# A change to a kernel

A Trainium2 kernel in raw Bass. Each change is traced through the code before it is run; then its result is given, and at the end why.

## The inputs

From the reference program:

~~~python
kernel_name = 'mk_gnn_ffn_d2_gnn_r8_9b8248'
~~~

The reference program's inputs, by name, type and shape:

~~~text
x: float32 [6250, 256]
src: int32 [100000]
dst: int32 [100000]
edge_attr_128: float32 [100000, 128]
L0_gnn_W: float32 [256, 8, 32]
L0_gnn_att_src: float32 [8, 32]
L0_gnn_att_dst: float32 [8, 32]
L0_gnn_bias: float32 [256]
L0_ffn_gamma: float32 [256]
L0_ffn_beta: float32 [256]
L0_ffn_Wr: float32 [256, 8]
L0_ffn_br: float32 [8]
L0_ffn_W1: float32 [8, 256, 512]
L0_ffn_b1: float32 [8, 512]
L0_ffn_W2: float32 [8, 512, 256]
L0_ffn_b2: float32 [8, 256]
L1_gnn_W_edge: float32 [128, 256]
L1_gnn_b_edge: float32 [256]
L1_gnn_W1: float32 [256, 256]
L1_gnn_b1: float32 [256]
L1_gnn_W2: float32 [256, 256]
L1_gnn_b2: float32 [256]
L1_gnn_eps: float32 []
L1_gnn_gamma: float32 [256]
L1_gnn_beta: float32 [256]
L1_ffn_router_w1: float32 [256, 128]
L1_ffn_router_b1: float32 [128]
L1_ffn_router_w2: float32 [128, 6]
L1_ffn_router_b2: float32 [6]
L1_ffn_expert_w1: float32 [6, 256, 256]
L1_ffn_expert_b1: float32 [6, 256]
L1_ffn_expert_w2: float32 [6, 256, 256]
L1_ffn_expert_b2: float32 [6, 256]
L1_ffn_expert_w3: float32 [6, 256, 256]
L1_ffn_expert_b3: float32 [6, 256]
~~~

## The kernel

This version passes the check below. Parts that the changes do not touch are left out, as marked.

~~~python
import concourse.bass as bass
from concourse import mybir
from contextlib import ExitStack
fp32 = mybir.dt.float32
bf16 = mybir.dt.bfloat16
i32 = mybir.dt.int32
i16 = mybir.dt.int16
u32 = mybir.dt.uint32
ALU = mybir.AluOpType
ACT = mybir.ActivationFunctionType
AX = mybir.AxisListType
P = 128
N = 6250
D = 256
KD = D // P
E = 100000
HEADS = 8
HD = D // HEADS
# ... lines 19 to 22 left out
NT = -(-N // P)
FULL_T = N // P
TAIL = N - FULL_T * P
CB = 8
EB = CB * P
NB = -(-E // EB)
NCH = NB * CB
# ... lines 30 to 35 left out
HC = CB // 2
BQ = P // CB
# ... lines 38 to 46 left out
NA = NT + 1
XW = D + 2
REGION = NT * P + GN
HW = HD + 1
MSG = HEADS * HW
SC = 2 * CB
NS = NCH // SC
SLOTS = 4
# ... lines 55 to 59 left out
def new_semaphore(nc, mem, ctx, name):
    s = ctx.enter_context(nc.semaphore(name))
    mem.used.append(s)
    return s
def gather_semaphore(nc, mem, name):
    return mem.top.enter_context(nc.semaphore(name))
# ... lines 66 to 71 left out
    mem.used = []
def body_pairs(eng, mem, body):
    at = slice(body, body + 1) if isinstance(body, int) else bass.ds(body, 1)
# ... lines 75 to 78 left out
    before = eng.snap(further + body)
    return first, count, before, further
def two_pairs(nc, eng, mem, body):
    at = slice(body, body + 2) if isinstance(body, int) else bass.ds(body, 2)
# ... lines 83 to 90 left out
def phase_front(nc, mem, a):
    WN = MSG + HEADS
    XB, HB_ = 2, 2
    with ExitStack() as ctx:
        sb = lambda n, s, d=fp32: ctx.enter_context(nc.sbuf_tensor(f"fr_{n}", s, d))
        pb = lambda n, s: ctx.enter_context(nc.psum_tensor(f"fr_{n}", s, fp32))
        sem = lambda n: new_semaphore(nc, mem, ctx, f"fr_{n}")
        room = mem.acc[:, :, :].rearrange("p t f -> p (t f)")
# ... lines 99 to 123 left out
        Wh = lambda k: W[:, k, 0:MSG].rearrange("p (h w) -> p h w", w=HW)
# ... lines 125 to 148 left out
        block = ctx.enter_context(nc.Block(no_gpsimd_drain=True))
# ... lines 150 to 180 left out
        def _(sp):
# ... lines 182 to 187 left out
            def store(n):
                s = n % HB_
                sp.wait_ge(h_taken, (n + 1) * RT)
                sp.dma_start(mem.h_table[n * RT * P:(n + 1) * RT * P, :].rearrange("(t p) f -> p t f", p=P),
                             hs[:, s, :, 0:MSG]).then_inc(h_stored[s], 16)
            store(0)
            sp.wait_ge(step, 6)
            sp.dma_start(mem.reset_flat[0:1].unsqueeze(0), first_reset[:, :]).then_inc(stored, 16)
# ... lines 196 to 210 left out
            sp.dma_start(flat[:, :, :], mem.range_flat[:, :].unsqueeze(0)).then_inc(back, 16)
# ... lines 212 to 219 left out
            sp.dma_start(mem.flags[:, :, :].rearrange("o k w -> o (k w)"),
                         mem.flags_flat[:, :].rearrange("k w -> (k w)").unsqueeze(0)).then_inc(flags_in, 16)
# ... lines 222 to 225 left out
        def _(dve):
# ... lines 227 to 253 left out
            def take(n):
# ... lines 255 to 257 left out
                v.tensor_copy(mem.a_node[:, tiles, 0:HEADS],
                              hs[:, s, :, 0:MSG].rearrange("p t (h w) -> p t h w", w=HW)[:, :, :, HD])
                v.tensor_copy(mem.a_node[:, tiles, HEADS:2 * HEADS], hs[:, s, :, MSG:WN]).then_inc(a_taken, 1)
# ... lines 261 to 270 left out
            for k in range(KD):
                for w in range(2):
                    v.tensor_tensor(prod[:, k, w, :].rearrange("p (h d) -> p h d", d=HD), Wh(k)[:, :, 0:HD],
                                    att[:, w, :].rearrange("p (h d) -> p h d", d=HD), ALU.mult).then_inc(prods, 1)
            norms(0)
            dve.wait_ge(prods, 2 * KD)
            for k in range(KD):
                for w, of in enumerate((Wh(k)[:, :, HD], W[:, k, MSG:WN])):
                    v.tensor_reduce(of, prod[:, k, w, :].rearrange("p (h d) -> p h d", d=HD), AX.X, ALU.add).then_inc(w_ready, 1)
# ... lines 280 to 315 left out
            for w, op in ((0, ALU.min), (1, ALU.max)):
                ins = v.tensor_reduce(mm[:, w, :], ps_m[0:CQ, w, :].rearrange("q (b c) -> q b c", c=CB), AX.X, op)
# ... lines 318 to 331 left out
            for h in range(2):
                at = slice(h * HEADS // 2, (h + 1) * HEADS // 2)
                v.tensor_copy(chain_rows[:, 0, at, 1:SC], any_end[:, 0, 0:SC - 1].unsqueeze(1)
                              .to_broadcast([NS, HEADS // 2, SC - 1])).then_inc(ends_step, 1)
                v.tensor_copy(chain_rows[:, 1, at, 1:SC], any_end[:, 1, SC - 1:0:-1].unsqueeze(1)
                              .to_broadcast([NS, HEADS // 2, SC - 1])).then_inc(ends_step, 1)
# ... lines 338 to 352 left out
            batches = lambda t: t[:, :].rearrange("p (b c) -> p b c", c=CB)
# ... lines 354 to 359 left out
            v.tensor_tensor(batches(rel_i), batches(mem.dst_e), base_f[:, 0:NB].unsqueeze(2).to_broadcast([P, NB, CB]),
# ... lines 361 to 367 left out
            v.tensor_scalar(mem.in_next[:, :], past_f[:, 0:NB], p_col, None, ALU.is_gt).then_inc(windowed, 1)
            v.tensor_scalar(mem.in_first[:, :], past_f[:, 0:NB], p_col, None, ALU.is_le).then_inc(windowed, 1)
# ... lines 370 to 446 left out
        def _(act):
            for k in range(KD):
                act.dma_start(Wh(k)[:, :, 0:HD], a["L0_gnn_W"][k * P:(k + 1) * P, :, :]).then_inc(w_in, 16)
# ... lines 450 to 452 left out
            for raw, e in ((raw_src, a["src"]), (raw_dst, a["dst"])):
# ... lines 454 to 456 left out
                act.dma_start(raw[edge_rows:edge_rows + 1, CQ - 1, 0:E % P],
                              e[whole + edge_rows * P:E].unsqueeze(0)).then_inc(loaded, 16)
# ... lines 459 to 462 left out
            act.dma_start(raw_next[edge_rows:edge_rows + 1, CQ - 1, 0:E % P - 1],
                          a["dst"][whole + 1 + edge_rows * P:E].unsqueeze(0)).then_inc(loaded, 16)
# ... lines 465 to 505 left out
def tile_at(tensor, t, w=None):
    if isinstance(t, int):
        return tensor[:, t, :] if w is None else tensor[:, t, 0:w]
    ap = tensor[:, bass.ds(t, 1), :] if w is None else tensor[:, bass.ds(t, 1), 0:w]
    return ap.rearrange("p a f -> p (a f)")
def col(tensor, t):
    return tensor[:, t:t + 1] if isinstance(t, int) else tensor[:, bass.ds(t, 1)]
# ... lines 513 to 520 left out
def cols(tensor, at, n):
    return tensor[:, at:at + n] if isinstance(at, int) else tensor[:, bass.ds(at, n)]
def chunks(tensor, at, n):
    return tensor[:, at:at + n, :] if isinstance(at, int) else tensor[:, bass.ds(at, n), :]
def last_plus(n, b):
    return not isinstance(b, int) or b + n < NB
def gather_rows(pool, mem, msg, landed, k, j):
    c, s = k * SC + j, k % SLOTS
    pool.indirect_dma_start(msg[:, s, j, :], None, mem.h_table[:, :],
                            bass.IndirectOffsetOnAxis(ap=mem.src_idx[:, c:c + 1].bitcast(u32), axis=0)).then_inc(landed[s], 16)
def phase_node_scores(nc, mem, msg, landed):
    with ExitStack() as ctx:
        sb = lambda n, s, d=fp32: ctx.enter_context(nc.sbuf_tensor(f"ns_{n}", s, d))
        sem = lambda n: new_semaphore(nc, mem, ctx, f"ns_{n}")
        both = sb("both", [P, NT, 2 * HEADS])
# ... lines 536 to 545 left out
        ps = ctx.enter_context(nc.psum_tensor("ns_ps", [P, 2 * 512], fp32))
        ps_e = ctx.enter_context(nc.psum_tensor("ns_pse", [P, 512], fp32))
        ps_n = ctx.enter_context(nc.psum_tensor("ns_psn", [P, 512], fp32))
# ... lines 549 to 552 left out
        block = ctx.enter_context(nc.Block(no_gpsimd_drain=True))
# ... lines 554 to 561 left out
        def _(pool):
            for j in range(AHEAD):
                gather_rows(pool, mem, msg, landed, 0, j)
        @block.scalar
        def _(act):
            for t in range(0, NA, RT):
                n = min(RT, NA - t)
                nc.scalar.activation(mem.acc[:, t:t + n, :].rearrange("p t f -> p (t f)"),
                                     mem.zeros[:, 0:1].to_broadcast([P, n * MSG]), ACT.Copy).then_inc(cleared, 1)
            act.wait_ge(cleared, NR + 1)
        @block.vector
        def _(dve):
# ... lines 574 to 576 left out
            def body(b):
                for j in range(CB):
                    c = b * CB + j
                    nc.vector.tensor_copy(ends[:, 0, :], cols(mem.src_idx, c, 1).to_broadcast([P, P])).then_inc(ends_ready, 1)
                    nc.vector.tensor_copy(ends[:, 1, :], cols(mem.dst_e, c, 1).to_broadcast([P, P])).then_inc(ends_ready, 1)
# ... lines 582 to 584 left out
                    with dve.Fori(0, NT) as t:
                        q = c * NT + t
                        dve.wait_ge(ends_taken, 2 * c + 2)
                        nc.vector.tensor_scalar(inside[:, :], end_rows[:, 0, :], col(mem.node_id, t), None,
# ... lines 589 to 592 left out
                    nc.vector.tensor_copy(spread[:, :, :], a_src[:, :].unsqueeze(2).to_broadcast([P, HEADS, P]))\
# ... lines 594 to 596 left out
                    with dve.Fori(0, NT) as t:
                        q = c * NT + t
                        dve.wait_ge(taken, c + 1)
                        nc.vector.tensor_scalar(inside[:, :], end_rows[:, 1, :], col(mem.node_id, t), None,
# ... lines 601 to 604 left out
                        nc.vector.tensor_tensor(cand[:, :, :], rows[:, :, :],
                                                outside[:, :].unsqueeze(1).to_broadcast([P, HEADS, P]), ALU.add).then_inc(step, 1)
# ... lines 607 to 609 left out
                        nc.vector.tensor_tensor(tile_at(best_src, t), tile_at(best_src, t), best[:, :], ALU.max).then_inc(step, 1)
# ... lines 611 to 619 left out
            for k in range(PARTS):
                part = mem.parts[:, 0:NT, k * 2 * HEADS:(k + 1) * 2 * HEADS]
                nc.vector.tensor_copy(part, left).then_inc(split, 1)
                dve.wait_ge(split, 2 * k + 4)
                if k < PARTS - 1:
                    nc.vector.tensor_tensor(rest[:, k, :, :], left, part, ALU.subtract).then_inc(split, 1)
# ... lines 626 to 628 left out
        def _(pe):
            def body(b):
                for j in range(CB):
                    c = b * CB + j
# ... lines 633 to 636 left out
                    with pe.Fori(0, NT) as t:
                        pe.wait_ge(inside_ready, c * NT + t + 1)
                        nc.tensor.matmul(ps_n[:, 0:HEADS], inside[:, :], tile_at(mem.a_node, t)[:, 0:HEADS],
# ... lines 640 to 645 left out
def phase_attention(nc, mem, acc, msg, landed):
    LEAD = 3
    with ExitStack() as ctx:
        sb = lambda n, s, d=fp32: ctx.enter_context(nc.sbuf_tensor(f"at_{n}", s, d))
        sem = lambda n: new_semaphore(nc, mem, ctx, f"at_{n}")
        member = [sb(f"member{k}", [P, CB, P]) for k in range(3)]
        first_t = sb("first_t", [P, 2, EB], bf16)
        more_t = sb("more_t", [P, EB], bf16)
        apart = [sb(f"apart{p}", [P, CB, P], bf16) for p in range(2)]
        dst_row = sb("dst_row", [P, 2, EB], i16)
        zeros = sb("zeros", [P, P], bf16)
        first_parts = sb("first_parts", [P, 2, 2, PT], bf16)
        more_parts = sb("more_parts", [P, 2, PT], bf16)
        resets = sb("resets", [P, 2, 2, P])
        chain_reset = sb("chain_reset", [1, 2, 2 * P])
        of_dst = sb("of_dst", [P, 2, SC, 2 * HEADS])
        score, shift, above = sb("score", [P, HEADS, SC]), sb("shift", [P, HEADS, SC]), sb("above", [P, HEADS, SC])
        run_f, run_b, run_to, run_max = (sb(n, [P, P]) for n in ("run_f", "run_b", "run_to", "run_max"))
# ... lines 664 to 670 stand in the diff
        ps_r = ctx.enter_context(nc.psum_tensor("at_psr", [P, 512], fp32))
        made, taken = sem("made"), sem("taken")
        first_marked, first_spread = sem("first_marked"), sem("first_spread")
        more_marked, more_spread = sem("more_marked"), sem("more_spread")
        first_cut, more_cut = sem("first_cut"), sem("more_cut")
# ... lines 676 to 681 stand in the diff
        more_ready, more_summed, more_out = sem("more_ready"), sem("more_summed"), sem("more_out")
        slot_read = sem("slot_read")
        reset_in = [sem(f"reset_in{s}") for s in range(2)]
# ... lines 685 to 690 stand in the diff
        edge_of = [ps_c[0:1, w * VW + P:(w + 1) * VW] for w in range(2)]
        block = ctx.enter_context(nc.Block(no_gpsimd_drain=True))
        def heads_first(tile, h0):
            return tile[:, :, h0:h0 + HEADS].rearrange("p c h -> p h c")
        def weight_col(s):
            return msg[:, s, :, :].rearrange("p c (h w) -> p h c w", w=HW)[:, :, :, HD]
        def steps(eng, do):
            rounds = (NS - LEAD - 1) // SLOTS
            with eng.Fori(0, rounds) as i:
                for s in range(SLOTS):
                    do(SLOTS * i + s, s, i)
            for k in range(rounds * SLOTS, NS):
                do(k, k % SLOTS, k // SLOTS)
        def later(n, k, s, i):
            return k + n, (s + n) % SLOTS, i + (s + n) // SLOTS
        def has(n, k):
            return not isinstance(k, int) or k + n < NS
# ... lines 708 to 710 left out
        def _(sp):
            for k in range(NS):
# ... lines 713 to 725 left out
                sp.dma_start(chain_reset[:, k % 2, :], mem.chain_flat[k, :].unsqueeze(0)).then_inc(chain_in[k % 2], 16)
        @block.gpsimd
        def _(pool):
            for k in range(NS):
                if k >= SLOTS:
                    pool.wait_ge(slot_read, k - SLOTS + 1)
                for j in range(AHEAD if k == 0 else 0, SC):
                    gather_rows(pool, mem, msg, landed, k, j)
        @block.vector
        def _(dve):
# ... lines 736 to 742 left out
            def mark(dst, b, r):
                return nc.vector.scalar_tensor_tensor(dst[:, :, :], mem.iota_row[:, :].unsqueeze(1).to_broadcast([P, CB, P]),
                                                      col(mem.neg_base, r),
                                                      cols(mem.key_e, b * CB, CB).unsqueeze(2).to_broadcast([P, CB, P]),
                                                      op0=ALU.subtract, op1=ALU.is_equal)
            def mark_t(k, p):
                dve.wait_ge(dst_in[p], 16 * k + 16)
                if not isinstance(k, int) or k > 0:
                    dve.wait_ge(first_spread, 2 * k + (p - 1))
                nc.vector.tensor_scalar(first_t[:, p, :], dst_row[:, p, :], col(mem.node_of, 2 * k + p), None,
                                        ALU.is_equal).then_inc(first_marked, 1)
            def mark_more_t(k, p, pair):
                _, count, further = pair
                with dve.If(count > 1):
                    with dve.Fori(1, count) as r:
                        dve.wait_ge(more_spread, further + r)
                        nc.vector.tensor_scalar(more_t[:, :], dst_row[:, p, :], col(mem.neg_base, r), col(mem.node_of, 2 * k + p),
                                                ALU.add, ALU.is_equal).then_inc(more_marked, 1)
            def take_spread(k, s):
                for p in range(2):
                    ins = nc.vector.tensor_reduce(of_dst[:, s % 2, p * CB:(p + 1) * CB, :],
                                                  ps_s[:, p, 0:CB * PT].rearrange("p (c k h) -> p c h k", c=CB, k=PARTS),
                                                  AX.X, ALU.add)
                ins.then_inc(taken, 1)
            def scores(k, s, i):
                dve.wait_ge(landed[s], 16 * SC * (i + 1))
                dve.wait_ge(taken, k + 1)
                if not isinstance(k, int) or k > 0:
# ... lines 771 to 789 left out
            def flag(k, w):
                return mem.flags[0:1, k, w:w + 1] if isinstance(k, int) else \
# ... lines 792 to 801 left out
                                               op0=ALU.add, op1=ALU.max).then_inc(chained, 1)
            def scan_edges(k, s, i):
                dve.wait_ge(carry_in, k + 1)
                nc.vector.tensor_tensor_scan(run_to[:, :], resets[:, s % 2, 0, :], turn, carry_col[:, 0:1],
                                             ALU.add, ALU.max).then_inc(scanned, 1)
                dve.wait_ge(scanned, 4 * k + 3)
                nc.vector.tensor_tensor_scan(run_max[:, ::-1], resets[:, s % 2, 1, ::-1], run_to[:, ::-1], carry_col[:, 1:2],
# ... lines 809 to 814 stand in the diff
                nc.vector.tensor_tensor(shift[:, :, :], score[:, :, :], above[:, :, :], ALU.subtract).then_inc(shifted, 1)
            def scale_less_one(k):
                dve.wait_ge(scale_in, k + 1)
# ... lines 818 to 827 stand in the diff
                dve.wait_ge(first_summed, 2 * k + p + 3)
                if p == 0:
# ... lines 830 to 839 stand in the diff
                dve.wait_ge(first_out, 2 * k + 2)
                dve.wait_ge(more_out, further + 1)
                of_tile = tile_at(acc, first).rearrange("p (h w) -> p h w", w=HW)
                nc.vector.scalar_tensor_tensor(of_tile, ps_r[:, 0:HEADS].unsqueeze(2).to_broadcast([P, HEADS, HW]), 1.0, of_tile,
                                               op0=ALU.add, op1=ALU.mult).then_inc(rescaled, 1)
            def further_windows(k, p, pairs):
                first, count, further = pairs
                with dve.If(count > 1):
                    with dve.Fori(1, count) as r:
                        dve.wait_ge(first_out, 2 * k + 4)
                        dve.wait_ge(more_out, further + r)
                        mark(member[2], 2 * k + p, r).then_inc(more_ready, 1)
# ... lines 852 to 873 left out
            def body(k, s, i):
                nxt = later(1, k, s, i)
                pairs = two_pairs(nc, dve, mem, 2 * k)
                if has(1, k):
                    scores(*nxt)
                weigh(k, s, 0)
                if has(1, k):
                    scan_chunks(*nxt)
                if has(2, k):
                    take_spread(k + 2, (s + 2) % SLOTS)
                weigh(k, s, 1)
                if has(LEAD, k):
                    ahead = two_pairs(nc, dve, mem, 2 * k + 2 * LEAD)
                    mark_t(k + LEAD, 0)
                if has(1, k):
# ... lines 889 to 892 left out
                if has(1, k):
                    scan_edges(*nxt)
                weigh(k, s, 3)
                if has(LEAD, k):
                    mark_t(k + LEAD, 1)
                if has(1, k):
# ... lines 899 to 904 left out
                if has(LEAD, k):
# ... lines 906 to 909 left out
        def _(pe):
            pe.wait_ge(made, 2)
            def spread_scores(k, pairs, free=None):
# ... lines 913 to 916 left out
                for p in range(2):
                    pe.wait_ge(first_cut, 2 * k + (p + 1))
                    pe.wait_ge(first_marked, 2 * k + (p + 1))
                    for j in range(CB):
# ... lines 921 to 925 left out
                for p in range(2):
                    _, count, further = pairs[p]
                    with pe.If(count > 1):
                        with pe.Fori(1, count) as r:
                            pe.wait_ge(more_cut, further + r)
                            pe.wait_ge(more_marked, further + r)
                            for j in range(CB):
# ... lines 933 to 950 left out
                    ins = nc.tensor.matmul(ps_t[:, 2 * P + w:2 * P + w + 1], carry_row[:, w, :, :].rearrange("p h c -> p (h c)"),
                                           mem.ones[0:1, 0:1], start=True, stop=True)
                ins.then_inc(carried, 1)
            def turn_max(k):
                pe.wait_ge(scanned, 4 * k + 4)
                nc.tensor.transpose(turn_back, run_max[:, :], mem.ident[:, :]).then_inc(turned_back, 1)
# ... lines 957 to 972 stand in the diff
                    ins.then_inc(first_summed, 1)
            def further_windows(k, s, p, pairs):
                _, count, further = pairs
                with pe.If(count > 1):
                    with pe.Fori(1, count) as r:
                        pe.wait_ge(more_ready, further + r)
# ... lines 979 to 987 left out
            def body(k, s, i):
                if has(1, k):
# ... lines 990 to 993 left out
                if has(1, k):
                    cross_chunks(k + 1)
                first_half(k, s, 0, 1)
                if has(1, k):
                    carry_columns(k + 1)
                if has(LEAD, k):
                    ahead = two_pairs(nc, pe, mem, 2 * k + 2 * LEAD)
                first_half(k, s, 1, 0)
                if has(1, k):
# ... lines 1003 to 1006 left out
                if has(LEAD, k):
# ... lines 1008 to 1010 left out
        def _(act):
            def cut(out, tile, k, p):
                b = 2 * k + p
                nc.scalar.activation(out[:, 0, :], tile_at(mem.parts, tile), ACT.Copy, scale=col(mem.in_first, b))
                return nc.scalar.activation(out[:, 1, :], tile_at(mem.parts, (tile + 1).with_bounds(min_val=0, max_val=NA - 1)),
                                            ACT.Copy, scale=col(mem.in_next, b))
            def cut_first(k, pairs):
                for p in range(2):
                    if not isinstance(k, int) or k > 0:
                        act.wait_ge(first_spread, 2 * k + (p - 1))
                    cut(first_parts[:, p, :, :], pairs[p][0], k, p).then_inc(first_cut, 1)
            def key_distance(k, p):
                b = 2 * k + p
                if not isinstance(k, int) or k > 0:
                    act.wait_ge(first_ready, b - 1)
                for j in range(CB):
                    ins = nc.scalar.activation(apart[p][:, j, :], mem.iota_row[:, :], ACT.Abs,
                                               bias=col(mem.key_e, b * CB + j), scale=-1.0)
                ins.then_inc(apart_ready, 1)
            def mark_first(k, p):
# ... lines 1031 to 1033 left out
                nc.scalar.activation(member[p][:, :, :], apart[p][:, :, :], ACT.Relu, bias=mem.ones[:, 0:1], scale=-1.0)\
# ... lines 1035 to 1040 left out
                            act.wait_ge(more_spread, further + r)
                            cut(more_parts, tile_of(first, r), k, p).then_inc(more_cut, 1)
            def take_carry(k):
                act.wait_ge(carried, k + 1)
                nc.scalar.activation(carry_col[:, :], ps_t[:, 2 * P:2 * P + 2], ACT.Copy).then_inc(carry_in, 1)
            def scale_of(k):
                act.wait_ge(chained, CHAINED * k + 5)
# ... lines 1048 to 1053 stand in the diff
                cut_first(k, pairs)
                cut_further(k, pairs)
            for p in range(2):
                key_distance(0, p)
            for p in range(2):
                mark_first(0, p)
            take_carry(0)
            scale_of(0)
            weights(0, 0)
            def body(k, s, i):
                if has(LEAD, k):
                    ahead = two_pairs(nc, act, mem, 2 * k + 2 * LEAD)
                    cut_first(k + LEAD, ahead)
                if has(1, k):
# ... lines 1068 to 1074 left out
                if has(LEAD, k):
# ... lines 1076 to 1079 left out
def phase_route(nc, mem, a, m, src):
    NE, BUFS = m.experts, 3
    with ExitStack() as ctx:
        sb = lambda n, s, d=fp32: ctx.enter_context(nc.sbuf_tensor(f"{m.name}r_{n}", s, d))
        pb = lambda n, s: ctx.enter_context(nc.psum_tensor(f"{m.name}r_{n}", s, fp32))
        sem = lambda n: new_semaphore(nc, mem, ctx, f"{m.name}r_{n}")
# ... lines 1086 to 1091 left out
        part = lambda n: sb(n, [P, RT, NE])
        L, L2, same, cand, at, number, region = (part(n) for n in ("L", "L2", "same", "cand", "at", "number", "region"))
        hot = [part(f"hot{w}") for w in range(2)]
        low, total, pos_f = sb("low", [P, RT]), sb("total", [P, RT]), sb("pos_f", [P, RT])
        top = [sb(f"top{w}", [P, NT]) for w in range(2)]
        diff, ex, sums = sb("diff", [P, NT]), sb("ex", [P, NT]), sb("sums", [P, NT])
        pos = sb("pos", [P, NR, 2, RT], i32)
        before = sb("before", [P, P])
# ... lines 1100 to 1109 left out
        if m.attention is not None:
            heads = m.attention[:, :, :].rearrange("p t (h w) -> p t h w", w=HW)
# ... lines 1112 to 1128 left out
        block = ctx.enter_context(nc.Block(no_gpsimd_drain=True))
# ... lines 1130 to 1142 left out
        def _(sp):
# ... lines 1144 to 1154 left out
            if m.router_hidden:
                sp.dma_start(wr1[:, :, :], a["L1_ffn_router_w1"].rearrange("(k p) h -> p k h", p=P)).then_inc(w_in, 16)
                sp.dma_start(br1[:, :], a["L1_ffn_router_b1"].unsqueeze(1), allow_slow_non_contiguous=True).then_inc(w_in, 16)
# ... lines 1158 to 1213 left out
        def _(dve):
# ... lines 1215 to 1220 left out
            wide = lambda of: of.unsqueeze(2).to_broadcast([P, RT, NE])
# ... lines 1222 to 1228 left out
            def denominators(tiles):
                chain(v.tensor_scalar(den[:, tiles, :], heads[:, tiles, :, HD], 1e-16, None, ALU.add))
                chain(v.reciprocal(den[:, tiles, :], den[:, tiles, :]))
            def scale(n):
                tiles = slice(n * RT, (n + 1) * RT)
                chain(v.tensor_tensor(part_x[:, :, :].rearrange("p t (h d) -> p t h d", d=HD), heads[:, tiles, :, 0:HD],
                                      den[:, tiles, :].unsqueeze(3).to_broadcast([P, RT, HEADS, HD]), ALU.mult))
                dve.sem_inc(heads_read, 1)
                dve.wait_ge(bias_in, 16)
                chain(v.tensor_tensor(part_x[:, :, :], part_x[:, :, :], bias[:, :].unsqueeze(1).to_broadcast([P, RT, D]), ALU.add))
# ... lines 1239 to 1264 left out
            def take_logits(n):
                dve.wait_ge(r_done, (n + 1) * RT)
                chain(v.tensor_tensor(L[:, :, :], ps_l[:, n % 2, 0:RT * NE].rearrange("p (t e) -> p t e", e=NE),
                                      br[:, :].unsqueeze(1).to_broadcast([P, RT, NE]), ALU.add))
# ... lines 1269 to 1364 left out
            chain(v.tensor_scalar(sums[:, :], ex[:, :], 1.0, None, ALU.add))
            chain(v.reciprocal(m.w12[:, :, 0], sums[:, :]))
# ... lines 1367 to 1458 left out
        def _(act):
# ... lines 1460 to 1491 left out
            def soften(n):
                act.wait_ge(raised, n + 1)
                nc.scalar.activation(L[:, :, :], L[:, :, :], ACT.Exp).then_inc(softened, 1)
# ... lines 1495 to 1521 left out
            nc.scalar.activation(ex[:, :], diff[:, :], ACT.Exp).then_inc(exp_done, 1)
# ... lines 1523 to 1526 left out
        ins = nc.scalar.activation(xT[:, k, 0:w], ps_t[:, k, 0:w], ACT.Identity,
                                   bias=m.gb[:, 1, k:k + 1], scale=m.gb[:, 0, k:k + 1])
    return ins
def phase_experts(nc, mem, a, m):
    NE, LAYERS = m.experts, len(m.weights)
    HB, hiddens = m.HB, m.hiddens
    HPG = hiddens * HB
    with ExitStack() as ctx:
        sb = lambda n, s, d=fp32: ctx.enter_context(nc.sbuf_tensor(f"{m.name}e_{n}", s, d))
        pb = lambda n, s: ctx.enter_context(nc.psum_tensor(f"{m.name}e_{n}", s, fp32))
        sem = lambda n: new_semaphore(nc, mem, ctx, f"{m.name}e_{n}")
# ... lines 1538 to 1554 left out
        block = ctx.enter_context(nc.Block(no_gpsimd_drain=True))
# ... lines 1556 to 1642 left out
        def _(act):
# ... lines 1644 to 1649 left out
            def turned(g):
                act.wait_ge(tr_done, g + 1)
                feature_major(nc, m, xT, ps_t, EN).then_inc(xt_ready, 1)
                act.wait_ge(dest_ready, g if isinstance(g, int) and g > 0 else (g if not isinstance(g, int) else 1))
                of = whose[:, g & 1, :, :] if isinstance(g, int) else \
# ... lines 1655 to 1666 left out
def phase_combine(nc, mem, m, out=None):
# ... lines 1668 to 1671 left out
    with ExitStack() as ctx:
        sb = lambda n, s, d=fp32: ctx.enter_context(nc.sbuf_tensor(f"{m.name}c_{n}", s, d))
        sem = lambda n: new_semaphore(nc, mem, ctx, f"{m.name}c_{n}")
# ... lines 1675 to 1677 left out
        block = ctx.enter_context(nc.Block(no_gpsimd_drain=True))
        @block.vector
        def _(dve):
            for n, (t0, nt) in enumerate(BLOCKS):
                s = n % BUFS
                dve.wait_ge(rows_in[s], 16 * (n // BUFS + 1))
                for w in range(2):
                    for j in range(nt):
                        t = t0 + j
                        ins = nc.vector.scalar_tensor_tensor(tile_at(mem.X, t), rows[:, s, j, w, :], m.w12[:, t, w:w + 1],
                                                             tile_at(mem.X, t), op0=ALU.mult, op1=ALU.add)
# ... lines 1689 to 1715 left out
def phase_combine_norm(nc, mem, m, xn, bias_ap, table):
# ... lines 1717 to 1720 left out
    with ExitStack() as ctx:
        sb = lambda n, s: ctx.enter_context(nc.sbuf_tensor(f"cn_{n}", s, fp32))
        sem = lambda n: new_semaphore(nc, mem, ctx, f"cn_{n}")
# ... lines 1724 to 1731 left out
        block = ctx.enter_context(nc.Block(no_gpsimd_drain=True))
# ... lines 1733 to 1758 left out
        def _(dve):
# ... lines 1760 to 1792 left out
            def add_bias(n):
                dve.wait_ge(scaled, n + 1)
                v.tensor_tensor(xn[:, tiles_of(n), 0:D], xn[:, tiles_of(n), 0:D],
                                bias[:, :].unsqueeze(1).to_broadcast([P, BLOCKS[n][1], D]), ALU.add).then_inc(biased, 1)
# ... lines 1797 to 1829 left out
def sparse_moe(nc, mem, a, m, src, out=None):
    with ExitStack() as ctx:
        sb = lambda n, s, d=fp32: ctx.enter_context(nc.sbuf_tensor(f"{m.name}_{n}", s, d))
# ... lines 1833 to 1849 left out
        if out is None:
            phase_combine_norm(nc, mem, m, mem.acc, a["L1_gnn_b_edge"], mem.xn_table)
        else:
            phase_combine(nc, mem, m, out)
def phase_edge_messages(nc, mem, a, acc):
    RING = 4
    with ExitStack() as ctx:
        sb = lambda n, s, d=fp32: ctx.enter_context(nc.sbuf_tensor(f"em_{n}", s, d))
        pb = lambda n, s: ctx.enter_context(nc.psum_tensor(f"em_{n}", s, fp32))
        sem = lambda n: new_semaphore(nc, mem, ctx, f"em_{n}")
        We = sb("We", [P, D])
        msg = sb("msg", [P, RING, CB, D])
        attr = sb("attr", [P, 2, CB, ED])
        attr_t = sb("attr_t", [P, 2, EB])
        member = [sb(f"member{k}", [P, CB, P]) for k in range(3)]
        ps_t = pb("pst", [P, 2, HC * P])
        ps_e = [pb(f"pse{s}", [P, HC, D]) for s in range(2)]
        ps_a = pb("psa", [P, 2, 512])
# ... lines 1868 to 1874 left out
        block = ctx.enter_context(nc.Block(no_gpsimd_drain=True))
# ... lines 1876 to 1885 left out
        def _(sp):
            sp.dma_start(We[:, :], a["L1_gnn_W_edge"]).then_inc(w_in, 16)
            def load(b, s, i):
                sp.wait_ge(tr_done, 2 * b + 2)
                if isinstance(b, int) and b == NB - 1:
# ... lines 1891 to 1896 left out
                else:
                    rows = a["edge_attr_128"][b * EB:(b + 1) * EB, :] if isinstance(b, int) else \
# ... lines 1899 to 1902 left out
        def _(pool):
            for b in range(NB):
# ... lines 1905 to 1907 left out
                for j in range(CB):
                    c = b * CB + j
                    pool.indirect_dma_start(msg[:, s, j, :], None, mem.xn_table[:, :],
# ... lines 1911 to 1913 left out
        def _(dve):
            dve.sem_inc(acc_done, 1)
            nc.vector.memset(acc[:, :, 0:D], 0.0).then_inc(cleared, 1)
            dve.wait_ge(cleared, 1)
            def mark(dst, b, r):
                return nc.vector.scalar_tensor_tensor(dst[:, :, :], mem.iota_row[:, :].unsqueeze(1).to_broadcast([P, CB, P]),
                                                      col(mem.neg_base, r),
                                                      cols(mem.key_e, b * CB, CB).unsqueeze(2).to_broadcast([P, CB, P]),
                                                      op0=ALU.subtract, op1=ALU.is_equal)
            def mark_first(b, s):
                mark(member[s % 2], b, 0).then_inc(first_ready, 1)
            def add(b, s, i):
                dve.wait_ge(landed[s], 16 * CB * (i + 1))
                for h in range(2):
                    half = slice(h * HC, (h + 1) * HC)
                    dve.wait_ge(e_done, 2 * b + (h + 5))
                    nc.vector.tensor_tensor(msg[:, s, half, :], ps_e[h][:, :, :], msg[:, s, half, :], ALU.add)\
                        .then_inc(add_done, 1)
            def accumulate(q, b, t, bank):
                dve.wait_ge(acc_done, q + 1)
                dve.wait_ge(summed, q + 2)
                sums = ps_a[:, bass.ds(bank, 1), 0:D].rearrange("p a f -> p (a f)")
                after = (t + 1).with_bounds(min_val=0, max_val=NA - 1)
                nc.vector.scalar_tensor_tensor(tile_at(acc, t, D), sums, col(mem.in_first, b), tile_at(acc, t, D),
                                               op0=ALU.mult, op1=ALU.add)
                nc.vector.scalar_tensor_tensor(tile_at(acc, after, D), sums, col(mem.in_next, b), tile_at(acc, after, D),
# ... lines 1940 to 1942 left out
            def body(b, s, i):
                first, count, before, further = body_pairs(dve, mem, b)
                with dve.If(count > 1):
                    with dve.Fori(1, count) as r:
                        dve.wait_ge(summed, before + r + is_further(r))
                        mark(member[2], b, r).then_inc(more_ready, 1)
# ... lines 1949 to 1955 left out
        def _(pe):
# ... lines 1957 to 1960 left out
            def turn(b, s, i, free=None):
                pe.wait_ge(attr_in[s % 2], 16 * (i + 1))
                for h in range(2):
                    pe.wait_ge(at_ready, 2 * b + (h + 1))
                    for j in range(HC):
                        ins = nc.tensor.transpose(ps_t[:, h, j * P:(j + 1) * P], attr[:, s % 2, h * HC + j, :], mem.ident[:, :])
# ... lines 1967 to 1969 left out
            def edge_linear(b, s):
                for h in range(2):
                    pe.wait_ge(at_ready, 2 * b + (h + 3))
                    pe.wait_ge(add_done, 2 * b + (h - 1))
                    for j in range(HC):
                        c = h * HC + j
                        ins = nc.tensor.matmul(ps_e[h][:, j, :], attr_t[:, s % 2, c * P:(c + 1) * P], We[:, :], start=True, stop=True)
                    ins.then_inc(e_done, 1)
            def products(bank, marks, s, b):
                for j in range(CB):
                    if bank == 0 and j % HC == 0:
                        pe.wait_ge(relu_done, 2 * b + (j // HC + 1))
                    ins = nc.tensor.matmul(ps_a[:, bank, 0:D], marks[:, j, :], msg[:, s, j, :], start=(j == 0), stop=(j == CB - 1))
# ... lines 1983 to 1985 left out
            for h in range(2):
                pe.wait_ge(at_ready, h + 3)
                for j in range(HC):
                    c = h * HC + j
                    ins = nc.tensor.matmul(ps_e[h][:, j, :], attr_t[:, 0, c * P:(c + 1) * P], We[:, :], start=True, stop=True)
                ins.then_inc(e_done, 1)
            def body(b, s, i):
# ... lines 1993 to 1999 left out
                products(0, member[s % 2], s, b).then_inc(summed, 1)
                with pe.If(count > 1):
                    with pe.Fori(1, count) as r:
                        pe.wait_ge(more_ready, further + r)
                        pe.wait_ge(acc_done, before + r + is_further(r))
                        products(1, member[2], s, b).then_inc(summed, 1)
            batches(pe, body)
        @block.scalar
        def _(act):
            act.sem_inc(at_ready, 2)
            def take_attr(b, s):
                for h in range(2):
                    act.wait_ge(tr_done, 2 * b + (h + 5))
                    act.wait_ge(e_done, 2 * b + (h + 1))
                    nc.scalar.activation(attr_t[:, s % 2, h * HC * P:(h + 1) * HC * P], ps_t[:, h, :], ACT.Copy)\
# ... lines 2015 to 2017 left out
            def body(b, s, i):
                for h in range(2):
                    half = slice(h * HC, (h + 1) * HC)
                    act.wait_ge(add_done, 2 * b + (h + 1))
                    nc.scalar.activation(msg[:, s, half, :], msg[:, s, half, :], ACT.Relu).then_inc(relu_done, 1)
# ... lines 2023 to 2025 left out
def hidden_of(acc, g, k, j=0, nt=None):
    w = min(GN, (NT - g * GT) * P)
    at = g * GT * MSG + k * w
    return acc[:, :, :].rearrange("p t f -> p (t f)")[:, at + j * P:at + (w if nt is None else (j + nt) * P)]
def phase_node_hidden(nc, mem, a, acc, scale, shift):
    NQ = NG + 1
    with ExitStack() as ctx:
        sb = lambda n, s, d=fp32: ctx.enter_context(nc.sbuf_tensor(f"ml_{n}", s, d))
        pb = lambda n, s: ctx.enter_context(nc.psum_tensor(f"ml_{n}", s, fp32))
        sem = lambda n: new_semaphore(nc, mem, ctx, f"ml_{n}")
# ... lines 2036 to 2051 left out
        block = ctx.enter_context(nc.Block(no_gpsimd_drain=True))
# ... lines 2053 to 2062 left out
        def _(dve):
# ... lines 2064 to 2067 left out
            def rows(g):
                if g >= 2:
                    dve.wait_ge(tr_done, g - 1)
                for j in range(tiles(g)):
                    t = g * GT + j
                    v.tensor_scalar(xn[:, t % 2, :], tile_at(mem.X, t), col(mem.mean, t), col(mem.rstd, t),
                                    ALU.subtract, ALU.mult).then_inc(xn_done, 1)
                    dve.wait_ge(xn_done, t + 1)
                    v.scalar_tensor_tensor(hs[:, g % 2, j, :], xn[:, t % 2, :], eps1[:, 0:1], tile_at(acc, t, D),
                                           op0=ALU.mult, op1=ALU.add).then_inc(hs_ready, 1)
            def see(g):
                dve.wait_ge(h2_ready, g + 1)
                w = min(GN, N - g * GN)
                for k in range(KD):
                    v.bn_stats(stats[:, k, g, :], hidden_of(acc, g, k)[:, 0:w]).then_inc(seen, 1)
# ... lines 2083 to 2094 left out
            v.tensor_scalar(shift[:, :], mv[:, :, 1], EPS, None, ALU.add).then_inc(step, 1)
# ... lines 2096 to 2100 left out
            v.tensor_tensor(shift[:, :], mv[:, :, 0], scale[:, :], ALU.mult).then_inc(step, 1)
            dve.wait_ge(step, 7)
            v.tensor_tensor(shift[:, :], vecs[:, 3, :], shift[:, :], ALU.subtract).then_inc(step, 1)
# ... lines 2104 to 2143 left out
        def _(act):
# ... lines 2145 to 2155 left out
            def second(g):
                act.wait_ge(m2_done, g + 1)
                w = tiles(g) * P
                for k in range(KD):
                    ins = nc.scalar.activation(hidden_of(acc, g, k), ps_h[:, 1, k, 0:w], ACT.Identity, bias=vecs[:, 1, k:k + 1])
# ... lines 2161 to 2171 left out
            nc.scalar.activation(std[:, :], shift[:, :], ACT.Sqrt).then_inc(rooted, 1)
def build(nc, a, out):
    mem = Mem()
    mem.NBP = CQ * BQ
    top = ExitStack()
    with top:
        sb = lambda n, s, d=fp32: top.enter_context(nc.sbuf_tensor(n, s, d))
        mem.x_sorted = nc.dram_tensor("x_sorted", [8 * REGION, XW], fp32, kind="Internal").ap()
        mem.y_table = nc.dram_tensor("y_table", [2 * NT * P + 2 * GN, D], fp32, kind="Internal").ap()
        mem.tick = top.enter_context(nc.semaphore("tick"))
        mem.used, mem.top = [], top
        dr = lambda n, s, d=fp32: nc.dram_tensor(n, s, d, kind="Internal").ap()
        mem.dst_flat, mem.reset_flat = dr("dst_flat", [NCH * P], i16), dr("reset_flat", [NCH * P + 1])
        mem.chain_flat, mem.flags_flat = dr("chain_flat", [NS, 2 * P]), dr("flags_flat", [NS, 3])
        mem.range_flat = dr("range_flat", [2, mem.NBP], i32)
        mem.h_table, mem.xn_table = dr("h_table", [NT * P, MSG]), dr("xn_table", [NT * P, D])
        mem.ident = sb("ident", [P, P])
        mem.perm = sb("perm", [P, 2, VW])
        mem.flags = sb("flags", [1, NS, 3])
        mem.iota_row = sb("iota_row", [P, P])
        mem.node_id = sb("node_id", [P, NT])
        mem.neg_base = sb("neg_base", [P, NT])
        mem.ones = sb("ones", [P, P])
        mem.zeros = sb("zeros", [P, P])
        mem.src_idx = sb("src_idx", [P, NCH], i32)
        mem.dst_e, mem.key_e = sb("dst_e", [P, NCH]), sb("key_e", [P, NCH])
        mem.node_of, mem.in_first, mem.in_next = sb("node_of", [P, NB]), sb("in_first", [P, NB]), sb("in_next", [P, NB])
        mem.general_steps = sb("general_steps", [1, 1], i32)
        mem.ranges = sb("ranges", [1, mem.NBP], i32)
        mem.mean, mem.rstd = sb("mean", [P, NT]), sb("rstd", [P, NT])
        mem.room = sb("room", [P, SLOTS * SC * MSG])
        mem.X = mem.room[:, 0:NT * D].rearrange("p (t f) -> p t f", f=D)
        mem.spare = mem.room[:, NT * D:]
        acc = mem.acc = sb("acc", [P, NA, MSG])
        with ExitStack() as inner:
            mem.parts = inner.enter_context(nc.sbuf_tensor("parts", [P, NA, PT], bf16))
# ... lines 2208 to 2210 left out
            msg = mem.room[:, :].rearrange("p (s c f) -> p s c f", s=SLOTS, c=SC)
# ... lines 2212 to 2260 left out
~~~

## The check

Each version is built for the chip and then run in the instruction-level simulator with its race detector on. The run must end, and the outputs must be finite and agree with the reference within bounds. A version can fail by a data race, a semaphore race, a deadlock, NaN or inf, wrong values, a read of memory that it has not written, or a refusal by the build. The simulator fills memory that was never written with NaN and refuses most reads of bytes that still belong to an earlier tile.

## Change 1, to the kernel above

~~~diff
--- before.py
+++ after.py
@@ -664,7 +664,8 @@
         carry_row, carry_col = sb("carry_row", [1, 2, HEADS, SC]), sb("carry_col", [P, 2])
         bound = sb("bound", [1, 2, HEADS])
         early, fall, scale, scale_1 = (sb(n, [1, HEADS]) for n in ("early", "fall", "scale", "scale_1"))
-        ps_a = ctx.enter_context(nc.psum_tensor("at_ps", [P, 3, 512], fp32))
+        ps_a = ctx.enter_context(nc.psum_tensor("at_ps", [P, 2, 512], fp32))
+        ps_w = ctx.enter_context(nc.psum_tensor("at_psw", [P, 512], fp32))
         ps_s = ctx.enter_context(nc.psum_tensor("at_pss", [P, 2, 512], fp32))
         ps_t = ctx.enter_context(nc.psum_tensor("at_pst", [P, 512], fp32))
         ps_c = ctx.enter_context(nc.psum_tensor("at_psc", [P, 512], fp32))
@@ -676,6 +677,7 @@
         scored, turned, scanned, crossed = sem("scored"), sem("turned"), sem("scanned"), sem("crossed")
         chained, carried, carry_in, turned_back = sem("chained"), sem("carried"), sem("carry_in"), sem("turned_back")
         shifted, weighted, msg_done = sem("shifted"), sem("weighted"), sem("msg_done")
+        weight_out = sem("weight_out")
         scale_in, scale_ready, scale_spread, rescaled = sem("scale_in"), sem("scale_ready"), sem("scale_spread"), sem("rescaled")
         apart_ready = sem("apart_ready")
         first_ready, first_summed, first_out = sem("first_ready"), sem("first_summed"), sem("first_out")
@@ -685,6 +687,8 @@
         chain_in = [sem(f"chain_in{s}") for s in range(2)]
         dst_in = [sem(f"dst_in{s}") for s in range(2)]
         CHAINED = 6
+        sums = [ps_a[:, 0, 0:MSG], ps_a[:, 1, 0:MSG], ps_r[:, HEADS:HEADS + MSG]]
+        weight_row = ps_w[:, 0:P]
         turn = ps_t[:, 0:P]
         turn_back = ps_t[:, P:2 * P]
         cross = [ps_c[0:1, w * VW:w * VW + P] for w in range(2)]
@@ -809,6 +813,8 @@
                                              ALU.add, ALU.max).then_inc(scanned, 1)
             def shift_scores(k, s, i):
                 dve.wait_ge(turned_back, k + 1)
+                if not isinstance(k, int) or k > 0:
+                    dve.wait_ge(weighted, k)
                 nc.vector.tensor_tensor(above[:, :, :], turn_back.rearrange("p (h c) -> p h c", c=SC),
                                         heads_first(of_dst[:, s % 2, :, :], HEADS), ALU.max).then_inc(shifted, 1)
                 dve.wait_ge(shifted, 2 * k + 1)
@@ -818,10 +824,10 @@
                 nc.vector.tensor_scalar(scale_1[:, :], scale[:, :], 1.0, None, ALU.subtract).then_inc(scale_ready, 1)
             def add_rows(bank, k, p, t):
                 b = 2 * k + p
-                nc.vector.scalar_tensor_tensor(tile_at(acc, t), ps_a[:, bank, 0:MSG], col(mem.in_first, b), tile_at(acc, t),
+                nc.vector.scalar_tensor_tensor(tile_at(acc, t), sums[bank], col(mem.in_first, b), tile_at(acc, t),
                                                op0=ALU.mult, op1=ALU.add)
                 after = (t + 1).with_bounds(min_val=0, max_val=NA - 1)
-                return nc.vector.scalar_tensor_tensor(tile_at(acc, after), ps_a[:, bank, 0:MSG], col(mem.in_next, b),
+                return nc.vector.scalar_tensor_tensor(tile_at(acc, after), sums[bank], col(mem.in_next, b),
                                                       tile_at(acc, after), op0=ALU.mult, op1=ALU.add)
             def add_first(k, p, pairs):
                 dve.wait_ge(first_out, 2 * k + p + 2)
@@ -830,10 +836,11 @@
                     dve.wait_ge(rescaled, k + 1)
                 add_rows(p, k, p, pairs[0]).then_inc(first_out, 1)
             def weigh(k, s, quarter):
-                dve.wait_ge(weighted, k + 1)
+                dve.wait_ge(weight_out, k + 1)
                 part = msg[:, s, quarter * HC:(quarter + 1) * HC, :].rearrange("p c (h w) -> p (c h) w", w=HW)
+                of_part = weight_row[:, quarter * HC * HEADS:(quarter + 1) * HC * HEADS]
                 nc.vector.tensor_tensor(part[:, :, 0:HD], part[:, :, 0:HD],
-                                        part[:, :, HD:HW].to_broadcast([P, HC * HEADS, HD]), ALU.mult).then_inc(msg_done, 1)
+                                        of_part.unsqueeze(2).to_broadcast([P, HC * HEADS, HD]), ALU.mult).then_inc(msg_done, 1)
             def rescale(k, pairs):
                 first, _, further = pairs
                 dve.wait_ge(scale_spread, k + 1)
@@ -957,16 +964,20 @@
             def spread_scale(k):
                 pe.wait_ge(scale_ready, k + 1)
                 pe.wait_ge(first_ready, 2 * k + 1)
+                if not has(1, k):
+                    pe.wait_ge(msg_done, 4 * k + 1)
                 nc.tensor.matmul(ps_r[:, 0:HEADS], member[0][0:1, 0, :], scale_1[:, :], start=True, stop=True).then_inc(scale_spread, 1)
             def products(which, k, s, p, half):
                 for j in range(half * HC, (half + 1) * HC):
                     c = p * CB + j
-                    ins = nc.tensor.matmul(ps_a[:, which, 0:MSG], member[which][:, j, :], msg[:, s, c, :], start=(j == 0), stop=(j == CB - 1))
+                    ins = nc.tensor.matmul(sums[which], member[which][:, j, :], msg[:, s, c, :], start=(j == 0), stop=(j == CB - 1))
                 return ins
             def first_half(k, s, p, half):
                 if half == 0:
                     pe.wait_ge(first_ready, 2 * k + p + 1)
                     pe.wait_ge(first_out, 2 * k + p + 1)
+                    if p == 0:
+                        pe.wait_ge(weighted, k + 1)
                 pe.wait_ge(msg_done, 4 * k + 2 * p + half + 1)
                 ins = products(p, k, s, p, half)
                 if half == 1:
@@ -1048,6 +1059,7 @@
                 nc.scalar.activation(scale[:, :], fall[:, :], ACT.Exp).then_inc(scale_in, 1)
             def weights(k, s):
                 act.wait_ge(shifted, 2 * k + 2)
+                nc.scalar.activation(weight_row.rearrange("p (c h) -> p h c", h=HEADS), shift[:, :, :], ACT.Exp).then_inc(weight_out, 1)
                 nc.scalar.activation(weight_col(s), shift[:, :, :], ACT.Exp).then_inc(weighted, 1)
             for k in range(LEAD):
                 pairs = two_pairs(nc, act, mem, 2 * k)
~~~

### Trace

1. The diff, hunk by hunk.
 - PSUM: `ps_a` goes from 3 to 2 banks, and `ps_w` (1 bank) is new.
 - New semaphore `weight_out`.
 - New views: `sums` (two in `ps_a`, the third is `ps_r[:, 8:272]`) and `weight_row = ps_w[:, 0:128]`.
 - `shift_scores`: an added wait on `weighted` ≥ k.
 - `add_rows`: its PSUM operand is `sums[bank]`.
 - `weigh`: waits on `weight_out`, and its multiplier comes from `weight_row`.
 - `spread_scale`: an added wait `msg_done` ≥ 4k+1 for the last step only.
 - `products`: output is `sums[which]`.
 - `first_half`: `weighted` ≥ k+1 at p = 0, half = 0.
 - `weights`: two Exp activations, one to PSUM and one to the message column.

2. PSUM space. Before: 3+2+1+1+1 = 8 banks. After: 2+1+2+1+1+1 = 8 banks. MSG = 8·33 = 264, so `ps_r[:, 8:272]` stays inside 512 fp32 columns. One matmul output lies in one bank. The space fits.

3. Shapes. `weight_row.rearrange("p (c h) -> p h c", h=8)` is [128, 8, 16], as `shift` is. Column index is c·8+h. Quarter q takes columns 32q to 32q+31, which are chunks 4q to 4q+3 with head fastest. `part` is `p (c h) w` over the same chunks, so value meets value. The broadcast gives [128, 32, 32], equal to `part[:, :, 0:HD]`. The Vector instruction has one PSUM tensor input and one SBUF input, which is within the one-PSUM-input rule. The Scalar write to PSUM is fp32, a 4-byte type, so it is legal.

4. Does `weigh` read `weight_row` before it is written? `weigh(k)` waits for `weight_out` ≥ k+1, and `weights` increments it once per k on completion of the PSUM write. k = 0: value 1 from the prologue's `weights(0, 0)`. Closed.

5. Can `weights(k+1)` overwrite `weight_row`, or collide on its bank, while `weigh(k, s, 3)` reads? The Scalar engine waits for `shifted` ≥ 2k+4, which the Vector engine gives in `shift_scores(k+1)`. That function needs `turned_back` ≥ k+2, which needs `scanned` from `scan_edges(k+1)`. In the body, `weigh(k, s, 3)` follows `scan_edges(*nxt)` directly, so `shift_scores(k+1)` can only come later. The Vector queue is strict FIFO, so the read is finished before the increment arrives. For k = 5: `shifted` ≥ 14 comes only after quarter 3 of step 5. The same chain keeps the bank apart.

6. `shift` is now read by two activations, and `weigh` no longer waits for the second. Who keeps `shift_scores(k)` from overwriting it? The added `dve.wait_ge(weighted, k)`: k = 1 wants 1, k = 7 wants 7, which is `weights(k-1)` finished in its second instruction. k = 0 has no earlier reader. The wait cannot block: `weigh(k-1)`, earlier in the Vector queue, has already waited for `weight_out` ≥ k, so only the second activation of `weights(k-1)` is left to finish. For `shift`, it replaces exactly what the old `weigh` wait gave.

7. The message column HD is written by the second activation while `weigh` writes columns 0 to 31 of each 33. The byte sets are disjoint: the old `part[:, :, HD:HW]` read is gone. The Tensor engine reads both. `first_half(k, s, 0, 0)` now waits for `weighted` ≥ k+1, and all later products of k follow it on the in-order matmul queue. `msg_done` covers the other columns. Column HD was read by `scores(k)` before the chain leading to `shifted`, so that overwrite is ordered too. The slot is refilled only after `slot_read`, whose increment is in omitted lines, but its consumers are products that follow these waits.

8. `ps_r` now has two uses. First: `rescale(k)` reads columns 0:8 on the Vector engine while further products write 8:272 in the same bank. The Tensor side waits for `more_ready` ≥ further+r, which comes from `mark(member[2], ...)`, preceded by `dve.wait_ge(first_out, 2 * k + 4)`. `add_first(k, 0)` itself waited for `rescaled` ≥ k+1. So the rescale read is done before any further product of k. Closed.

9. Second: `spread_scale` uses start=True and clears the bank's bits. Can that break an open further group? The Trainium skill's PSUM page states that such a matmul clears bits, not data, over the bank. A further group consists of products issued by one iteration on an engine that runs matmuls in order. The printed callers give no place for a spread within it, and the closed data of columns 8:272 survive.

10. Third: can `spread_scale(k)` write the bank while the Vector engine still reads `sums[2]` for step k-1? `scale_ready` alone may be given before that step's further windows. The call lines of `spread_scale` are left out, in the area 990 to 993 or 1003 to 1006. The body begins with an `if has(1, k)` block, whose natural content is the transpose of scores k+1, which waits on `scored` from `scores(*nxt)`. That is the first Vector work of body k, after the whole body k-1 and its further reads. For the last step that block vanishes, and the added `msg_done` ≥ 4k+1 takes its place: it is given by `weigh(k, s, 0)`, the first Vector work of the last body. The condition matches the gap precisely, although the position cannot be confirmed.

11. Does this last wait deadlock? With K = NS-1, `weigh(K, s, 0)` needs only `weight_out` ≥ NS, which comes from step K's shift in body K-1. `rescale(K)`, the consumer of `scale_spread`, takes body K's `pairs`, and nothing is printed before `weigh(k, s, 0)` except reading pairs and scores. If the spread is called in body K, there is no cycle. Were it called one body earlier, the wait could stall, but the printed lines do not show that. Earlier K values, static NS-2 included, have `has(1, k)` true and add no wait.

12. `sums[bank]` needs Python integers. `add_first` passes p, and `member[which]` already indexes a list. Results keep the 2-D shape of `ps_a[:, bank, 0:MSG]`. One more semaphore is registered by the same helper as the rest.

13. Weighing. No certain fault appears. The riskiest new access is the Tensor write to `ps_r[:, 0:8]` against the Vector read of `ps_r[:, 8:272]` from the preceding step. It is closed at the end by `pe.wait_ge(msg_done, 4 * k + 1)` and earlier, as far as the shape of the body shows, by the transpose's wait on scores k+1. The remaining doubt is the hidden position of `spread_scale`, which would give a bank conflict or a stall. The forecast is a pass.

Verdict before the run: it passes the check (chance of passing: 75 in 100).

### Result

The version passed the check. It also gave the right result on a Trainium2 chip.

## Why change 1 passed

A near version failed with a data race:

~~~text
PsumBankConflict: PSUM bank conflict (core 0): PE WRITE(at_psr) and the earlier DVE READ(at_psr) both use PSUM bank 7, partitions 0-31, and nothing orders them: the earlier instruction is DVE instruction #242 and engine PE is only synchronized with DVE instructions through #241.
Prior Instruction I-5773 : DVE TensorTensor wait:S[at_weight_out]>=R[DVE_tmp_5762] out=[dt.float32@room_set:[[16896, 128], [33, 32], [1, 32]]] in=[dt.float32@room_set:[[16896, 128], [33, 32], [1, 32]], dt.float32@at_psr_set+8:[[512, 128], [1, 32], [0, 32]]] op=AluOpType.mult  update:S[at_msg_done]++1
[cut]
~~~

From that version to this one (the hunks that bear on the fault; 2 others are left out):

~~~diff
--- before.py
+++ after.py
@@ -665,10 +665,10 @@
         bound = sb("bound", [1, 2, HEADS])
         early, fall, scale, scale_1 = (sb(n, [1, HEADS]) for n in ("early", "fall", "scale", "scale_1"))
-        ps_a = ctx.enter_context(nc.psum_tensor("at_ps", [P, 3, 512], fp32))
+        ps_a = ctx.enter_context(nc.psum_tensor("at_ps", [P, 2, 512], fp32))
+        ps_w = ctx.enter_context(nc.psum_tensor("at_psw", [P, 512], fp32))
         ps_s = ctx.enter_context(nc.psum_tensor("at_pss", [P, 2, 512], fp32))
         ps_t = ctx.enter_context(nc.psum_tensor("at_pst", [P, 512], fp32))
         ps_c = ctx.enter_context(nc.psum_tensor("at_psc", [P, 512], fp32))
         ps_r = ctx.enter_context(nc.psum_tensor("at_psr", [P, 512], fp32))
-        WEIGHTS, IOTA = HEADS, HEADS + 2 * P
         made, taken = sem("made"), sem("taken")
         first_marked, first_spread = sem("first_marked"), sem("first_spread")
@@ -688,4 +688,6 @@
         dst_in = [sem(f"dst_in{s}") for s in range(2)]
         CHAINED = 6
+        sums = [ps_a[:, 0, 0:MSG], ps_a[:, 1, 0:MSG], ps_r[:, HEADS:HEADS + MSG]]
+        weight_row = ps_w[:, 0:P]
         turn = ps_t[:, 0:P]
         turn_back = ps_t[:, P:2 * P]
@@ -695,6 +697,4 @@
         def heads_first(tile, h0):
             return tile[:, :, h0:h0 + HEADS].rearrange("p c h -> p h c")
-        def weight_row(s):
-            return ps_r[:, WEIGHTS + s % 2 * P:WEIGHTS + (s % 2 + 1) * P]
         def weight_col(s):
             return msg[:, s, :, :].rearrange("p c (h w) -> p h c w", w=HW)[:, :, :, HD]
@@ -839,5 +839,5 @@
                 dve.wait_ge(weight_out, k + 1)
                 part = msg[:, s, quarter * HC:(quarter + 1) * HC, :].rearrange("p c (h w) -> p (c h) w", w=HW)
-                of_part = weight_row(s)[:, quarter * HC * HEADS:(quarter + 1) * HC * HEADS]
+                of_part = weight_row[:, quarter * HC * HEADS:(quarter + 1) * HC * HEADS]
                 nc.vector.tensor_tensor(part[:, :, 0:HD], part[:, :, 0:HD],
                                         of_part.unsqueeze(2).to_broadcast([P, HC * HEADS, HD]), ALU.mult).then_inc(msg_done, 1)
@@ -965,9 +965,11 @@
                 pe.wait_ge(scale_ready, k + 1)
                 pe.wait_ge(first_ready, 2 * k + 1)
+                if not has(1, k):
+                    pe.wait_ge(msg_done, 4 * k + 1)
                 nc.tensor.matmul(ps_r[:, 0:HEADS], member[0][0:1, 0, :], scale_1[:, :], start=True, stop=True).then_inc(scale_spread, 1)
             def products(which, k, s, p, half):
                 for j in range(half * HC, (half + 1) * HC):
                     c = p * CB + j
-                    ins = nc.tensor.matmul(ps_a[:, which, 0:MSG], member[which][:, j, :], msg[:, s, c, :], start=(j == 0), stop=(j == CB - 1))
+                    ins = nc.tensor.matmul(sums[which], member[which][:, j, :], msg[:, s, c, :], start=(j == 0), stop=(j == CB - 1))
                 return ins
             def first_half(k, s, p, half):
~~~

The easiest place to break is bank `at_psr`, which the Tensor engine writes in `spread_scale`. The near version put `weight_row(s)` into the same bank. Its message names a Vector TensorTensor that reads `at_psr_set+8`, waits on `at_weight_out` and updates `at_msg_done`: that is `weigh`, in its first quarter by the offsets. The Tensor write is likely the `spread_scale` matmul into `ps_r[:, 0:HEADS]`, since the near version's `products` wrote `ps_a`. The columns differ, but the bank and partitions 0-31 are shared. The engine was synchronized only through Vector #241, one short of #242. The Trainium skill's PSUM page gives the same rule: guard by bank and quadrant, not by address.

`ps_w = ctx.enter_context(nc.psum_tensor("at_psw", [P, 512], fp32))` with `weight_row = ps_w[:, 0:P]` takes `weigh` out of that bank. Room comes from moving the third sum to `ps_r[:, HEADS:HEADS + MSG]`; the total stays at 8 banks. This creates a new Vector reader of `at_psr`, `add_rows` with `sums[2]`. For the last step, `pe.wait_ge(msg_done, 4 * k + 1)` puts the spread after the preceding body's Vector work. Whatever orders the earlier steps lies in lines that are left out. A run without that added wait: not run.

The trace in hindsight. The forecast was right. Steps 8, 10 and 11 decided it: they treat `ps_r` as one bank with two uses, and tie the added `msg_done` wait to the first Vector work of the last body. Step 5 orders `weight_row` only against the Scalar engine; the trace never says that its separate bank removes the conflict between `weigh` and `spread_scale`, which is likely what the near version hit. Step 10 guessed the content of the left-out `has(1, k)` block, step 11 was conditional on the body that calls `spread_scale`, and step 7 rested on unseen parts of `scores` and of the `slot_read` increment. The pass settles for the checker that the hidden position gives neither a bank conflict nor a stall; the separate chip run gave the right result.

To carry over. When a change moves a PSUM operand into or out of a shared bank, list every engine's accesses to that bank whatever their columns, and find the wait ordering each pair of accesses by two different engines, especially in the last iteration where a conditional block and its waits disappear.
